# A change to a kernel

A Trainium2 kernel in Tile for eight cores. Each change is traced through the code before it is run; then its result is given, and at the end why.

## The inputs

From the reference program:

~~~python
kernel_name = 'mk_prb_d1_jaxref_r4_92c536'
~~~

The reference program's inputs, by name, type and shape, before any split over the cores:

~~~text
L0_attn_x: bfloat16 [4, 1024, 256]
L0_attn_W_qkv: bfloat16 [256, 768]
L0_attn_b_qkv: bfloat16 [768]
L0_attn_W_out: bfloat16 [256, 256]
L0_attn_b_out: bfloat16 [256]
L0_ffn_w_gate: bfloat16 [16, 256]
L0_ffn_w1_e: bfloat16 [16, 128, 256]
L0_ffn_w3_e: bfloat16 [16, 128, 256]
L0_ffn_w2_e: bfloat16 [16, 256, 128]
L0_ffn_w1_s: bfloat16 [256, 256]
L0_ffn_w3_s: bfloat16 [256, 256]
L0_ffn_w2_s: bfloat16 [256, 256]
~~~

## The kernel

This version passes the check below.

~~~python
import contextlib
import numpy as np
import ml_dtypes
import concourse.bass as bass
import concourse.tile as tile
from concourse import mybir
AF = mybir.ActivationFunctionType
OP = mybir.AluOpType
BF = mybir.dt.bfloat16
F32 = mybir.dt.float32
I32 = mybir.dt.int32
AX = mybir.AxisListType
ET = mybir.EngineType
C0 = 54.0
BMAX = 128.0
MMAX = 10.0
def input_shard_spec():
    return {"L0_attn_x": (("core_a", "core_b"), None, None)}
NCB = 128 + 4 * 128 + 8 + 64
def _tables():
    bf = ml_dtypes.bfloat16
    cb = np.zeros((128, NCB), np.float32)
    cb[:, :128] = np.eye(128)
    for gg in range(2):
        for j in range(4):
            for r in range(16):
                src = 16 * (4 * gg + j)
                cb[src + r, 128 + gg * 256 + 32 * j + r] = 1.0
                rot, sg = (r + 8, -1.0) if r < 8 else (r - 8, 1.0)
                cb[src + rot, 128 + gg * 256 + 128 + 32 * j + r] = sg
                cb[src + r, 640 + 4 * gg + j] = 1.0
                for hg in range(2):
                    g = 2 * hg + gg
                    cb[32 * j + r, 648 + g * 16 + 4 * g + j] = 1.0
    cf = np.zeros((128, 16), np.float32)
    for v in range(4):
        cf[32 * v : 32 * v + 32, v % 2] = 1.0
        cf[32 * v : 32 * v + 32, 2 + v % 2] = -1.0
        cf[32 * v + 16, 4] = -4.0 * C0
        cf[32 * v + 16, 5] = 1.0
    inv = 1.0 / 10000.0 ** (np.arange(0, 16, 2, dtype=np.float64) / 16)
    ang = np.arange(1024)[None, :] * inv[:, None]
    cos, sin = np.cos(ang), np.sin(ang)
    tb = np.zeros((128, 2, 1024), np.float32)
    for p in range(128):
        tb[p, 0] = cos[p % 8]
        tb[p, 1] = sin[p % 8]
    return cb.astype(bf), cf, tb.astype(bf)
def kernel(tc: tile.TileContext, ins: dict, outs: list) -> None:
    nc = tc.nc
    cb_np, cf_np, tb_np = _tables()
    cb_d = nc.inline_tensor(cb_np, name="cbt")
    cf_d = nc.inline_tensor(cf_np, name="cft")
    tb_d = nc.inline_tensor(tb_np, name="ropet")
    x2 = ins["L0_attn_x"][0]
    wqkv, bqkv = ins["L0_attn_W_qkv"], ins["L0_attn_b_qkv"]
    wout, bout = ins["L0_attn_W_out"], ins["L0_attn_b_out"]
    wg = ins["L0_ffn_w_gate"]
    w1e, w3e, w2e = ins["L0_ffn_w1_e"], ins["L0_ffn_w3_e"], ins["L0_ffn_w2_e"]
    w1s, w3s, w2s = ins["L0_ffn_w1_s"], ins["L0_ffn_w3_s"], ins["L0_ffn_w2_s"]
    out = outs[0]
    with contextlib.ExitStack() as es:
        cp = es.enter_context(tc.sbuf_pool(name="const", bufs=1))
        wk = es.enter_context(tc.sbuf_pool(name="work", bufs=3))
        pp = es.enter_context(tc.psum_pool(name="ps", bufs=2))
        dp = es.enter_context(tc.tile_pool(name="dram", bufs=1, space=bass.MemoryType.DRAM))
        BUFS = {"s": 2, "g": 1, "u": 1, "a0": 1, "a1": 1}
        def ps(shape, dtype, tag, name):
            return pp.tile(shape, dtype, tag=tag, bufs=BUFS[tag], name=name)
        xt = cp.tile([128, 8, 256], BF, name="xt")
        cb = cp.tile([128, NCB], BF, name="cb")
        brow = cp.tile([6, 128], BF, name="brow")
        cf = cp.tile([128, 16], F32, name="cf")
        wn = cp.tile([128, 2, 768], BF, name="wn")
        tb = cp.tile([128, 2, 1024], BF, name="tb")
        bor = cp.tile([1, 256], BF, name="bor")
        wo = cp.tile([128, 2, 256], BF, name="wo")
        w1T = cp.tile([128, 2, 18 * 128], BF, name="w1T")
        w3T = cp.tile([128, 2, 18 * 128], BF, name="w3T")
        wx = cp.tile([128, 2, 18 * 128], BF, name="wx")
        w2T = cp.tile([128, 18, 256], BF, name="w2T")
        wgT = cp.tile([128, 2, 16], BF, name="wgT")
        xrT = cp.tile([128, 2, 512], BF, name="xrT")
        tq = cp.tile([128, 2, 512], BF, name="tq")
        xo = cp.tile([128, 4, 256], BF, name="xo")
        ones = cp.tile([128, 128], BF, name="ones")
        warm = cp.tile([128, 1], F32, name="warm")
        epst = cp.tile([128, 1], F32, name="epst")
        zb = cp.tile([128, 512], BF, name="zb")
        w1f = w1e[:, :, :].rearrange("e f h -> (e f) h")
        w3f = w3e[:, :, :].rearrange("e f h -> (e f) h")
        w2f = w2e[:, :, :].rearrange("e h f -> (e h) f")
        with tc.manual_schedule(engines={ET.SP, ET.Activation, ET.Pool, ET.DVE}):
            for b in range(2):
                nc.scalar.dma_start(out=xt[:, 4 * b : 4 * b + 4, :], in_=x2[b * 512 : (b + 1) * 512, :].rearrange("(t p) c -> p t c", p=128))
            nc.gpsimd.dma_start(out=cb[:], in_=cb_d[:, :])
            nc.gpsimd.dma_start(out=brow[:], in_=bqkv[:].rearrange("(o n) -> o n", n=128))
            nc.scalar.dma_start(out=cf[:], in_=cf_d[:, :])
            nc.scalar.dma_start(out=wn[:], in_=wqkv[:, :].rearrange("(k p) n -> p k n", p=128))
            nc.scalar.dma_start(out=tb[:], in_=tb_d[:, :, :])
            nc.vector.memset(epst[:], 1e-5)
            nc.vector.memset(zb[:], 0.0)
            nc.vector.memset(ones[:], 1.0)
            nc.scalar.activation(out=warm[:], in_=epst[:], func=AF.Sqrt)
            pid = nc.partition_id()
            half = pid % 2
            own = half * 512
            nc.gpsimd.dma_start(out=tq[:], in_=tb_d[:, :, bass.ds(own, 512)])
            nc.gpsimd.dma_start(out=wo[:], in_=wout[:, :].rearrange("(k p) n -> p k n", p=128))
            nc.gpsimd.dma_start(out=bor[:], in_=bout[:].rearrange("(o n) -> o n", o=1))
            nc.gpsimd.dma_start(out=xo[:], in_=x2[bass.ds(own, 512), :].rearrange("(t p) c -> p t c", p=128))
            nc.sync.dma_start_transpose(out=xrT[:], in_=x2[bass.ds(own, 512), :])
            nc.sync.dma_start_transpose(out=wgT[:], in_=wg[:, :])
            nc.sync.dma_start_transpose(out=w1T[:, :, 2048:2304], in_=w1s[:, :])
            nc.sync.dma_start_transpose(out=w3T[:, :, 2048:2304], in_=w3s[:, :])
            nc.sync.dma_start_transpose(out=w2T[:, 16:18, :], in_=w2s[:, :])
            def swap(c0, c1):
                nc.sync.dma_start(out=wx[0:64, :, c0:c1], in_=w1T[64:128, :, c0:c1])
                nc.sync.dma_start(out=wx[64:128, :, c0:c1], in_=w3T[0:64, :, c0:c1])
            for q in range(4):
                nc.sync.dma_start_transpose(out=w1T[:, :, q * 512 : (q + 1) * 512], in_=w1f[q * 512 : (q + 1) * 512, :])
                nc.sync.dma_start_transpose(out=w3T[:, :, q * 512 : (q + 1) * 512], in_=w3f[q * 512 : (q + 1) * 512, :])
                if q == 0:
                    swap(2048, 2304)
                nc.sync.dma_start_transpose(
                    out=w2T[:, q * 4 : (q + 1) * 4, :].rearrange("p e h -> p (e h)").rearrange("p (o n) -> p o n", o=1),
                    in_=w2f[q * 1024 : (q + 1) * 1024, :],
                )
                if q > 0:
                    swap(q * 512 - 512, q * 512)
            swap(1536, 2048)
        ident = cb[:, 0:128]
        bm8 = cb[:, 640:648]
        def sel(gg, s):
            return cb[:, 128 + gg * 256 + s * 128 : 256 + gg * 256 + s * 128]
        acc = [ps([128, 512], F32, f"a{r}", f"acc{r}") for r in range(2)]
        for r in range(2):
            nc.tensor.matmul(acc[r][:], lhsT=zb[64 * r : 64 * r + 64, 0:128], rhs=zb[64 * r : 64 * r + 64, :], start=True, stop=True)
        mv = cp.tile([128, 8, 2], F32, name="mv")
        rstd = cp.tile([128, 8], F32, name="rstd")
        nmr = cp.tile([128, 8], F32, name="nmr")
        xn = cp.tile([128, 8, 256], BF, name="xn")
        xnT = cp.tile([128, 2, 1024], BF, name="xnT")
        bcol = cp.tile([128, 8], F32, name="bcol")
        with tc.manual_schedule(engines={ET.PE, ET.Activation, ET.DVE}):
            def warmup(k):
                for i in range(k):
                    nc.tensor.matmul(acc[i % 2][:], lhsT=zb[:, 0:128], rhs=zb[:], start=True, stop=True)
            warmup(28)
            pb = ps([128, 8], BF, "g", "pb")
            nc.tensor.transpose(pb[:, 0:6], brow[:], ident[0:6, 0:6])
            st = cp.tile([128, 8, 6], F32, name="st")
            def stats(i):
                nc.vector.bn_stats(out=st[:, i, :], in_=xt[:, i, :])
            def aggr(i):
                nc.vector.bn_aggr(out=mv[:, i, :], in_=st[:, i, :])
            def root(b):
                sl = slice(4 * b, 4 * b + 4)
                nc.scalar.activation(out=rstd[:, sl], in_=mv[:, sl, 1], func=AF.Sqrt, bias=epst[:])
            def norm(b):
                sl = slice(4 * b, 4 * b + 4)
                nc.vector.reciprocal(out=rstd[:, sl], in_=rstd[:, sl])
                nc.vector.scalar_tensor_tensor(out=nmr[:, sl], in0=mv[:, sl, 0], scalar=-1.0, in1=rstd[:, sl], op0=OP.mult, op1=OP.mult)
                for i in range(4 * b, 4 * b + 4):
                    nc.vector.tensor_scalar(
                        out=xn[:, i, :], in0=xt[:, i, :], scalar1=rstd[:, i : i + 1], scalar2=nmr[:, i : i + 1],
                        op0=OP.mult, op1=OP.add,
                    )
            def tpose(b):
                for k in range(2):
                    pt = ps([128, 512], BF, "gu"[k], "pt")
                    for i in range(4):
                        nc.tensor.transpose(pt[:, i * 128 : (i + 1) * 128], xn[:, 4 * b + i, k * 128 : (k + 1) * 128], ident)
                    if b == 1 and k == 0:
                        nc.vector.tensor_copy(out=xnT[:, k, b * 512 : (b + 1) * 512], in_=pt[:])
                    else:
                        nc.scalar.copy(out=xnT[:, k, b * 512 : (b + 1) * 512], in_=pt[:])
            stats(0)
            for i in range(1, 8):
                stats(i)
                aggr(i - 1)
                if i == 4:
                    root(0)
            aggr(7)
            root(1)
            nc.scalar.activation(out=warm[:], in_=rstd[:, 7:8], func=AF.Tanh)
            norm(0)
            tpose(0)
            warmup(4)
            norm(1)
            nc.vector.tensor_copy(out=bcol[:, 0:6], in_=pb[:, 0:6])
            tpose(1)
        xoT = cp.tile([128, 2, 512], BF, name="xoT")
        nc.vector.tensor_copy(out=xoT[:], in_=xnT[:, :, bass.ds(own, 512)])
        xs = cp.tile([128, 2, 512], BF, name="xs")
        nc.gpsimd.dma_start(out=xs[0:64], in_=xoT[64:128])
        nc.gpsimd.dma_start(out=xs[64:128], in_=xoT[0:64])
        Qz = cp.tile([128, 4, 2, 512], BF, name="Qz")
        Kf = cp.tile([128, 4, 1024], BF, name="Kf")
        sq = [cp.tile([128, 1536], BF, name=f"sq{h}") for h in range(2)]
        ksum = cp.tile([128, 4], F32, name="ksum")
        krs, qrs = {}, {}
        def prep_a(hg):
            kqb = wk.tile([128, 1536], BF, name="kqb", bufs=2)
            kb, qb = kqb[:, 512:1536], kqb[:, 0:512]
            kr = wk.tile([128, 2, 1024], BF, name="kr", bufs=2)
            pk = ps([128, 2, 512], F32, "s", "pk")
            for hf in range(2):
                hs = slice(hf * 512, (hf + 1) * 512)
                for k in range(2):
                    nc.tensor.matmul(pk[:, hf, :], lhsT=wn[:, k, 256 + hg * 128 : 384 + hg * 128], rhs=xnT[:, k, hs], start=(k == 0), stop=(k == 1))
                nc.scalar.activation(out=kb[:, hs], in_=pk[:, hf, :], func=AF.Identity, bias=bcol[:, 2 + hg : 3 + hg])
                nc.vector.tensor_tensor(out=kr[:, :, hs], in0=kb[:, hs].unsqueeze(1).to_broadcast([128, 2, 512]), in1=tb[:, :, hs], op=OP.mult)
            pq = ps([128, 512], F32, "g", "pq")
            for k in range(2):
                nc.tensor.matmul(pq[:], lhsT=wn[:, k, hg * 128 : (hg + 1) * 128], rhs=xoT[:, k, :], start=(k == 0), stop=(k == 1))
            nc.scalar.activation(out=qb, in_=pq[:], func=AF.Identity, bias=bcol[:, hg : hg + 1])
            qr = wk.tile([128, 2, 512], BF, name="qr", bufs=2)
            nc.vector.tensor_tensor(out=qr[:], in0=qb.unsqueeze(1).to_broadcast([128, 2, 512]), in1=tq[:], op=OP.mult)
            (nc.gpsimd if hg == 0 else nc.vector).tensor_tensor(out=sq[hg][:], in0=kqb[:], in1=kqb[:], op=OP.mult)
            krs[hg], qrs[hg] = kr, qr
        def prep_b(hg):
            kr, qr = krs[hg], qrs[hg]
            for gg in range(2):
                g = 2 * hg + gg
                pk2 = ps([128, 2, 512], F32, "s", "pk2")
                for hf in range(2):
                    hs = slice(hf * 512, (hf + 1) * 512)
                    for s in range(2):
                        nc.tensor.matmul(pk2[:, hf, :], lhsT=sel(gg, s), rhs=kr[:, s, hs], start=(s == 0), stop=(s == 1))
                nc.scalar.activation(out=Kf[:, g, :], in_=pk2[:].rearrange("p a b -> p (a b)"), func=AF.Identity, bias=cf[:, 5:6], accum_out=ksum[:, g : g + 1])
                pq2 = ps([128, 512], F32, "u", "pq2")
                for s in range(2):
                    nc.tensor.matmul(pq2[:], lhsT=sel(gg, s), rhs=qr[:, s, :], start=(s == 0), stop=(s == 1))
                Qf = wk.tile([128, 512], BF, name="Qf", bufs=2)
                nc.vector.tensor_scalar(out=Qf[:], in0=pq2[:], scalar1=cf[:, 4:5], scalar2=None, op0=OP.add)
                for jj in range(2):
                    nc.vector.tensor_scalar(out=Qz[:, g, jj, :], in0=Qf[:], scalar1=cf[:, jj : jj + 1], scalar2=None, op0=OP.mult)
        def guard():
            pn = ps([128, 12, 16], F32, "s", "pn")
            for hg in range(2):
                for i in range(12):
                    nc.tensor.matmul(pn[:, i, hg * 8 : hg * 8 + 8], lhsT=sq[hg][:, i * 128 : (i + 1) * 128], rhs=bm8, start=True, stop=True)
            mx = cp.tile([128, 2, 16], BF, name="mx")
            nc.vector.tensor_reduce(out=mx[:, 0, :], in_=pn[:, 0:4, :].rearrange("p t h -> p h t"), axis=AX.X, op=OP.max)
            nc.vector.tensor_reduce(out=mx[:, 1, :], in_=pn[:, 4:12, :].rearrange("p t h -> p h t"), axis=AX.X, op=OP.max)
            ks2 = cp.tile([128, 4], BF, name="ks2")
            kss = cp.tile([128, 4], F32, name="kss")
            nc.vector.tensor_scalar(out=kss[:], in0=ksum[:], scalar1=BMAX / MMAX / 1024.0, scalar2=None, op0=OP.mult)
            nc.vector.tensor_tensor(out=ks2[:], in0=kss[:], in1=kss[:], op=OP.mult)
            pnt = ps([16, 2, 128], BF, "s", "pnt")
            for s in range(2):
                nc.tensor.transpose(pnt[:, s, :], mx[:, s, :], ident)
            mq = cp.tile([16, 4], F32, name="mq")
            nc.vector.tensor_reduce(out=mq[:, 0:2], in_=pnt[:], axis=AX.X, op=OP.max)
            pkb = ps([16, 8], F32, "s", "pkb")
            for g in range(4):
                nc.tensor.matmul(pkb[:, 0:1], lhsT=cb[:, 648 + g * 16 : 664 + g * 16], rhs=ks2[:, g : g + 1], start=(g == 0), stop=(g == 3))
            nc.vector.tensor_tensor(out=mq[:, 2:3], in0=mq[:, 1:2], in1=pkb[:, 0:1], op=OP.max)
            nc.vector.tensor_tensor(out=mq[:, 3:4], in0=mq[:, 0:1], in1=mq[:, 2:3], op=OP.mult)
            fl = cp.tile([16, 1], BF, name="fl")
            nc.vector.tensor_scalar(out=fl[:], in0=mq[:, 3:4], scalar1=(4.0 * BMAX) ** 2, scalar2=None, op0=OP.is_lt)
            pf = ps([1, 8], F32, "s", "pf")
            nc.tensor.matmul(pf[:, 0:1], lhsT=fl[:], rhs=ones[0:16, 0:1], start=True, stop=True)
            fi = cp.tile([1, 1], I32, name="fi")
            nc.vector.tensor_copy(out=fi[:], in_=pf[:, 0:1])
            good = nc.values_load(fi[0:1, 0:1], engines=[ET.PE, ET.DVE], min_val=0, max_val=16)
            with tc.If(good < 16, preferred_fallthrough_block=False):
                true_max()
        def true_max():
            idf = wk.tile([128, 128], F32, name="idf", bufs=1)
            nc.vector.tensor_copy(out=idf[:], in_=ident)
            M = wk.tile([128, 4, 128], F32, name="M", bufs=1)
            nc.vector.memset(M[:], 0.0)
            for g in range(4):
                for j in range(4):
                    rs = slice(64 * (j // 2), 64 * (j // 2) + 64)
                    for qt in range(4):
                        sp = ps([128, 2, 512], F32, "s", "sp")
                        for hf in range(2):
                            nc.tensor.matmul(sp[:, hf, :], lhsT=Qz[rs, g, j % 2, qt * 128 : (qt + 1) * 128], rhs=Kf[rs, g, hf * 512 : (hf + 1) * 512], start=True, stop=True)
                        nc.vector.tensor_reduce(out=M[:, qt, 32 * j + 16 : 32 * j + 17], in_=sp[:].rearrange("p a b -> p (a b)"), axis=AX.X, op=OP.max)
                MT = ps([128, 512], F32, "g", "MT")
                for qt in range(4):
                    nc.tensor.transpose(MT[:, qt * 128 : (qt + 1) * 128], M[:, qt, :], idf[:])
                for jj in range(2):
                    nc.vector.scalar_tensor_tensor(out=Qz[:, g, jj, :], in0=MT[:], scalar=cf[:, 2 + jj : 3 + jj], in1=Qz[:, g, jj, :], op0=OP.mult, op1=OP.add)
        cbc = [cp.tile([128, 4, 2, 16, 32], BF, name=f"cbc{c}") for c in range(2)]
        def gate():
            pg = ps([128, 128], F32, "u", "pg")
            for i in range(4):
                for k in range(2):
                    nc.tensor.matmul(pg[:, i * 16 : (i + 1) * 16], lhsT=xrT[:, k, i * 128 : (i + 1) * 128], rhs=wgT[:, k, :], start=(k == 0), stop=(k == 1))
            for k in range(2):
                nc.tensor.matmul(pg[:, 64:80], lhsT=ones[:], rhs=wgT[:, k, :], start=(k == 0), stop=(k == 1))
            V, G = nc.vector, nc.gpsimd
            mo = cp.tile([128, 4, 2], F32, name="mo")
            nc.vector.tensor_copy(out=mo[:], in_=mv[:, bass.ds(half * 4, 4), :])
            ro = cp.tile([128, 4], F32, name="ro")
            nc.vector.tensor_copy(out=ro[:], in_=rstd[:, bass.ds(half * 4, 4)])
            pgs = cp.tile([128, 5, 16], F32, name="pgs")
            V.tensor_copy(out=pgs[:], in_=pg[:, 0:80].rearrange("p (t e) -> p t e", e=16))
            lg = cp.tile([128, 4, 16], F32, name="lg")
            G.tensor_tensor(out=lg[:], in0=pgs[:, 4:5, :].to_broadcast([128, 4, 16]), in1=mo[:, :, 0:1].to_broadcast([128, 4, 16]), op=OP.mult)
            G.tensor_tensor(out=lg[:], in0=pgs[:, 0:4, :], in1=lg[:], op=OP.subtract)
            G.tensor_tensor(out=lg[:], in0=lg[:], in1=ro[:].unsqueeze(2).to_broadcast([128, 4, 16]), op=OP.mult)
            nc.scalar.activation(out=lg[:], in_=lg[:], func=AF.Tanh, scale=0.5)
            sc = cp.tile([128, 4, 4, 4], F32, name="sc")
            scf = sc[:].rearrange("p t g e -> p (t g e)")
            G.tensor_scalar(out=scf, in0=lg[:].rearrange("p t e -> p (t e)"), scalar1=0.5, scalar2=0.5, op0=OP.mult, op1=OP.add)
            s2 = scf.rearrange("p (n a b) -> p n a b", a=2, b=2)
            hi = cp.tile([128, 16, 2], F32, name="hi")
            lo = cp.tile([128, 16, 2], F32, name="lo")
            V.tensor_tensor(out=hi[:], in0=s2[:, :, :, 0], in1=s2[:, :, :, 1], op=OP.max)
            V.tensor_tensor(out=lo[:], in0=s2[:, :, :, 0], in1=s2[:, :, :, 1], op=OP.min)
            V.tensor_tensor(out=lo[:], in0=hi[:], in1=lo[:], op=OP.add)
            gs = cp.tile([128, 4, 4], F32, name="gs")
            gsf = gs[:].rearrange("p t g -> p (t g)")
            gt1 = cp.tile([128, 16], F32, name="gt1")
            V.tensor_tensor(out=gt1[:], in0=lo[:, :, 0], in1=lo[:, :, 1], op=OP.max)
            V.tensor_tensor(out=gsf, in0=hi[:, :, 0], in1=hi[:, :, 1], op=OP.add)
            V.tensor_tensor(out=gsf, in0=gsf, in1=gt1[:], op=OP.max)
            rk = cp.tile([128, 4, 4], F32, name="rk")
            cmp_ = cp.tile([128, 4, 4], F32, name="cmp_")
            V.memset(rk[:], 0.0)
            for a in range(4):
                ga = gs[:, :, a : a + 1]
                if a > 0:
                    V.tensor_tensor(out=cmp_[:, :, 0:a], in0=ga.to_broadcast([128, 4, a]), in1=gs[:, :, 0:a], op=OP.is_gt)
                if a < 3:
                    V.tensor_tensor(out=cmp_[:, :, a + 1 : 4], in0=ga.to_broadcast([128, 4, 3 - a]), in1=gs[:, :, a + 1 : 4], op=OP.is_ge)
                V.memset(cmp_[:, :, a : a + 1], 0.0)
                V.tensor_tensor(out=rk[:], in0=rk[:], in1=cmp_[:], op=OP.add)
            al = cp.tile([128, 4, 4], F32, name="al")
            V.tensor_scalar(out=al[:], in0=rk[:], scalar1=1.5, scalar2=None, op0=OP.is_lt)
            mk = cp.tile([128, 4, 16], F32, name="mk")
            mk4 = mk[:].rearrange("p t (g e) -> p t g e", e=4)
            sp1 = cp.tile([128, 4, 4, 4], F32, name="sp1")
            G.tensor_scalar(out=sp1[:].rearrange("p t g e -> p (t g e)"), in0=scf, scalar1=1.0, scalar2=None, op0=OP.add)
            G.tensor_tensor(out=mk4, in0=sp1[:], in1=al[:].unsqueeze(3).to_broadcast([128, 4, 4, 4]), op=OP.mult)
            m8 = cp.tile([128, 4, 8], F32, name="m8")
            rep = cp.tile([128, 4, 16], F32, name="rep")
            for i in range(4):
                V.max(out=m8[:, i, :], in_=mk[:, i, :])
            V.memset(m8[:, :, 4:8], 0.0)
            for i in range(4):
                V.match_replace(out=rep[:, i, :], in_to_replace=m8[:, i, :], in_values=mk[:, i, :], imm_value=-2.0)
            cw = cp.tile([128, 4, 16], F32, name="cw")
            V.scalar_tensor_tensor(out=cw[:], in0=rep[:], scalar=-2.0, in1=sc[:].rearrange("p t g e -> p t (g e)"), op0=OP.is_equal, op1=OP.mult)
            cw4 = cw[:].rearrange("p t (g e) -> p t g e", e=4)
            V.tensor_tensor(out=cw4, in0=cw4, in1=al[:].unsqueeze(3).to_broadcast([128, 4, 4, 4]), op=OP.mult)
            ws = cp.tile([128, 4], F32, name="ws")
            V.tensor_reduce(out=ws[:], in_=cw[:], axis=AX.X, op=OP.add)
            V.tensor_scalar(out=ws[:], in0=ws[:], scalar1=1e-6, scalar2=2.0, op0=OP.add, op1=OP.mult)
            V.reciprocal(out=ws[:], in_=ws[:])
            cwb = cp.tile([128, 4, 16], BF, name="cwb")
            V.tensor_tensor(out=cwb[:], in0=cw[:], in1=ws[:].unsqueeze(2).to_broadcast([128, 4, 16]), op=OP.mult)
            cT = cp.tile([128, 2, 32], BF, name="cT")
            V.transpose(out=cT[:].rearrange("p c k -> p (c k)"), in_=cwb[:].rearrange("p t e -> p (t e)"))
            for c in range(2):
                cd = dp.tile([128, 32], BF, name=f"cd{c}")
                G.dma_start(out=cd[:], in_=cT[:, c, :])
                G.dma_start(
                    out=cbc[c][:].rearrange("p a t e k -> p (a t e k)"),
                    in_=cd[:].rearrange("r k -> (r k)").rearrange("(o n) -> o n", o=1).to_broadcast([128, 4096]),
                )
        Va = cp.tile([128, 8, 16, 17], BF, name="Va")
        nc.gpsimd.memset(Va[:, :, :, 16:17], 1.0)
        def vproj(tiles):
            for i in tiles:
                pv_ = ps([128, 256], F32, "gu"[i % 2], "pv_")
                for k in range(2):
                    nc.tensor.matmul(pv_[:], lhsT=xnT[:, k, i * 128 : (i + 1) * 128], rhs=wn[:, k, 512:768], start=(k == 0), stop=(k == 1))
                dst = Va[:, i, :, 0:16]
                src = pv_[:].rearrange("p (h d) -> p h d", d=16)
                nc.scalar.copy(out=dst, in_=src)
        xres = cp.tile([128, 4, 256], F32, name="xres")
        def residual():
            bvT = cp.tile([128, 2, 128], BF, name="bvT")
            for k in range(2):
                nc.vector.tensor_scalar(out=bvT[:, k, :], in0=ones[:], scalar1=bcol[:, 4 + k : 5 + k], scalar2=None, op0=OP.mult)
            pbo = ps([128, 256], F32, "u", "pbo")
            for k in range(2):
                nc.tensor.matmul(pbo[:], lhsT=bvT[:, k, :], rhs=wo[:, k, :], start=(k == 0), stop=False)
            nc.tensor.matmul(pbo[:], lhsT=ones[0:1, :], rhs=bor[0:1, :], start=False, stop=True)
            brd = cp.tile([128, 256], F32, name="brd")
            nc.scalar.copy(out=brd[:], in_=pbo[:])
            for i in range(4):
                nc.gpsimd.tensor_tensor(out=xres[:, i, :], in0=xo[:, i, :], in1=brd[:], op=OP.add)
        def gu_mm(gp, up, e, a, ts):
            for kk in range(4):
                for r, dst in ((0, gp), (1, up)):
                    src, w = (xoT, (w1T, w3T)[r]) if kk % 2 == r else (xs, wx)
                    rs = slice(64 * r, 64 * r + 64)
                    nc.tensor.matmul(dst[:, a, :], lhsT=w[rs, kk // 2, e * 128 : (e + 1) * 128], rhs=src[rs, kk // 2, ts], start=(kk == 0), stop=(kk == 3))
        def silu_u(gp, up, out_, shape, comb):
            t = wk.tile(shape, BF, name="t")
            nc.scalar.activation(out=t[:], in_=gp[:], func=AF.Tanh, scale=0.5)
            uc = wk.tile(shape, BF, name="uc")
            if comb is None:
                nc.vector.tensor_scalar(out=uc[:], in0=up[:], scalar1=0.5, scalar2=None, op0=OP.mult)
            else:
                nc.vector.tensor_tensor(
                    out=uc[:].rearrange("p e (a k) -> p a e k", k=32), in0=up[:].rearrange("p e (a k) -> p a e k", k=32), in1=comb, op=OP.mult
                )
            av = wk.tile(shape, BF, name="av")
            nc.vector.scalar_tensor_tensor(out=av[:], in0=t[:], scalar=1.0, in1=gp[:], op0=OP.add, op1=OP.mult)
            nc.gpsimd.tensor_tensor(out=out_, in0=av[:], in1=uc[:], op=OP.mult)
        def y_mm(h, a, ts, e):
            for r in range(2):
                rs = slice(64 * r, 64 * r + 64)
                nc.tensor.matmul(acc[r][:, 0:256], lhsT=h[rs, a, ts], rhs=w2T[rs, e, :], start=False, stop=True, skip_group_check=True)
        hsh = [cp.tile([128, 2, 256], BF, name=f"hsh{c}") for c in range(2)]
        class Shared:
            def __init__(self, c):
                self.c = c
            def first(self):
                self.gp = ps([128, 2, 256], F32, "g", "gps")
                self.up = ps([128, 2, 256], F32, "u", "ups")
                gu_mm(self.gp, self.up, 16, 0, slice(self.c * 256, (self.c + 1) * 256))
            def second(self):
                gu_mm(self.gp, self.up, 17, 1, slice(self.c * 256, (self.c + 1) * 256))
                silu_u(self.gp, self.up, hsh[self.c][:], [128, 2, 256], None)
            def third(self):
                pass
        class Group:
            def __init__(self, n):
                self.t, self.q = n // 4, n % 4
                self.ts = slice(self.t * 128, self.t * 128 + 128)
            def first(self):
                self.gp = ps([128, 4, 128], F32, "g", "gp")
                self.up = ps([128, 4, 128], F32, "u", "up")
                for a in range(2):
                    gu_mm(self.gp, self.up, 4 * self.q + a, a, self.ts)
            def second(self):
                for a in range(2, 4):
                    gu_mm(self.gp, self.up, 4 * self.q + a, a, self.ts)
                self.h = wk.tile([128, 4, 128], BF, name="h")
                silu_u(self.gp, self.up, self.h[:], [128, 4, 128], cbc[self.t // 2][:, :, self.t % 2, 4 * self.q : 4 * self.q + 4, :])
            def third(self):
                if self.q == 0:
                    for a in range(2):
                        y_mm(hsh[self.t // 2], a, slice((self.t % 2) * 128, (self.t % 2) * 128 + 128), 16 + a)
                for a in range(4):
                    y_mm(self.h, a, slice(0, 128), 4 * self.q + a)
                if self.q == 3:
                    yx = xres[:, self.t, :]
                    nc.vector.tensor_tensor(out=yx, in0=acc[0][:, 0:256], in1=yx, op=OP.add)
                    nc.vector.tensor_tensor(out=yx, in0=acc[1][:, 0:256], in1=yx, op=OP.add)
                    if self.t < 3:
                        for r in range(2):
                            nc.vector.memset(acc[r][:, 0:256], 0.0)
        mine = [cp.tile([128, 2, 256], BF, name=f"mine{c}") for c in range(2)]
        every = [cp.tile([128, 8, 512], BF, name=f"every{c}") for c in range(2)]
        on = [cp.tile([128, 2, 256], BF, name=f"on{c}") for c in range(2)]
        its = [(c, g, kt) for c in range(2) for g in range(4) for kt in range(8)]
        ptile = {}
        def scores(n):
            c, g, kt = its[n]
            s = ps([128, 2, 512], F32, "s", "s")
            for r in range(2):
                rs = slice(64 * r, 64 * r + 64)
                nc.tensor.matmul(s[:, r, :], lhsT=Kf[rs, g, kt * 128 : (kt + 1) * 128], rhs=Qz[rs, g, :, c * 256 : (c + 1) * 256], start=True, stop=True)
            return s
        def exps(n, s):
            p = wk.tile([128, 4, 256], BF, name="p", bufs=6)
            nc.scalar.activation(out=p[:].rearrange("p j q -> p (j q)"), in_=s[:].rearrange("p a b -> p (a b)"), func=AF.Exp, scale=0.25)
            ptile[n] = p
        def pvs(n):
            c, g, kt = its[n]
            p = ptile.pop(n)
            for j in range(4):
                for q in range(2):
                    o = 256 + (j * 2 + q) * 17
                    for r in range(2):
                        rs = slice(64 * r, 64 * r + 64)
                        nc.tensor.matmul(acc[r][:, o : o + 17], lhsT=p[rs, j, q * 128 : (q + 1) * 128], rhs=Va[rs, kt, 4 * g + j, :], start=False, stop=True, skip_group_check=True)
            if kt == 7:
                pa = wk.tile([128, 4, 2, 17], F32, name="pa")
                paf = pa[:].rearrange("p j q d -> p (j q d)")
                nc.vector.tensor_copy(out=paf, in_=acc[0][:, 256:392])
                if n < 63:
                    nc.vector.memset(acc[0][:, 256:392], 0.0)
                nc.vector.tensor_tensor(out=paf, in0=acc[1][:, 256:392], in1=paf, op=OP.add)
                if n < 63:
                    nc.vector.memset(acc[1][:, 256:392], 0.0)
                rl = wk.tile([128, 4, 2], F32, name="rl")
                nc.vector.reciprocal(out=rl[:], in_=pa[:, :, :, 16])
                for q in range(2):
                    nc.vector.tensor_tensor(
                        out=on[c][:, q, g * 64 : (g + 1) * 64].rearrange("p (j d) -> p j d", d=16), in0=pa[:, :, q, 0:16],
                        in1=rl[:, :, q : q + 1].to_broadcast([128, 4, 16]), op=OP.mult,
                    )
        def outproj(c):
            pt2 = ps([128, 2, 2, 128], BF, "u", "pt2")
            for q in range(2):
                for k in range(2):
                    nc.tensor.transpose(pt2[:, q, k, :], on[c][:, q, k * 128 : (k + 1) * 128], ident)
            oT = wk.tile([128, 2, 2, 128], BF, name="oT", bufs=1)
            nc.vector.tensor_copy(out=oT[:], in_=pt2[:])
            po = ps([128, 2, 256], F32, "g", "po")
            for q in range(2):
                for k in range(2):
                    nc.tensor.matmul(po[:, q, :], lhsT=oT[:, q, k, :], rhs=wo[:, k, :], start=(k == 0), stop=(k == 1))
            nc.vector.tensor_tensor(out=mine[c][:], in0=po[:], in1=xres[:, 2 * c : 2 * c + 2, :], op=OP.add)
        def send(c):
            with tc.collective(replica_groups=[list(range(8))], shared_outs=[every[c][:]], sems=1) as cc:
                (recv,) = cc.sems
                inc = cc.remote_dma_broadcast_einops(every[c][:], mine[c][:].rearrange("p q f -> p (q f)"), remote_sem=recv, repeat="R p f -> S p R f")
                cc.wait_inc(recv, inc, acquire=[every[c][:]])
            ov = out[:, :, :].rearrange("b t f -> (b t) f").rearrange("(r c q p) f -> c p r q f", r=8, c=2, q=2)
            for q in range(2):
                nc.sync.dma_start(out=ov[c][:, :, q, :], in_=every[c][:, :, q * 256 : (q + 1) * 256])
        with tc.manual_schedule(engines={ET.PE}):
            prep_a(0)
            gate()
            prep_a(1)
            warmup(3)
            prep_b(0)
            residual()
            vproj(range(0, 2))
            prep_b(1)
            vproj(range(2, 8))
        guard()
        groups = [Shared(0)] + [Group(n) for n in range(8)] + [Shared(1)] + [Group(n) for n in range(8, 16)]
        at = {}
        for m, gr in enumerate(groups):
            s0 = int(m * 3.3)
            at.setdefault(s0, []).append(gr.first)
            at.setdefault(s0 + 1, []).append(gr.second)
            s2 = s0 + 6
            if s2 % 8 == 1:
                s2 += 1
            at.setdefault(s2, []).append(gr.third)
            if m in (2, 11):
                at[s2].append(lambda c=m // 9, gr=gr: nc.gpsimd.tensor_copy(out=every[c][:, 0, 0:4], in_=gr.h[:, 0, 0:4]))
        with tc.manual_schedule(engines={ET.PE, ET.Activation}):
            exps(0, scores(0))
            for n in range(66):
                if n + 1 < 64:
                    sn = scores(n + 1)
                late = n % 8 < 2
                if 1 <= n <= 64 and not late:
                    pvs(n - 1)
                for f in at.get(n, ()):
                    f()
                if n + 1 < 64:
                    exps(n + 1, sn)
                if 1 <= n <= 64 and late:
                    pvs(n - 1)
                if n == 37:
                    outproj(0)
                    send(0)
            outproj(1)
            send(1)
~~~

## The check

Each version is built for the chip and then run in the instruction-level simulator with its race detector on. The run must end, and the outputs must be finite and agree with the reference within bounds. A version can fail by a data race, a semaphore race, a deadlock, NaN or inf, wrong values, a read of memory that it has not written, or a refusal by the build. The simulator fills memory that was never written with NaN and refuses most reads of bytes that still belong to an earlier tile. Tile gives a tile its slot at its first write; tiles of one tag take their slots in the order in which the code first writes them, while other ready work may be reordered; a deadlock over slots is found when the kernel is built.

## Change 1, to the kernel above

~~~diff
--- before.py
+++ after.py
@@ -406,10 +406,13 @@
             av = wk.tile(shape, BF, name="av")
             nc.vector.scalar_tensor_tensor(out=av[:], in0=t[:], scalar=1.0, in1=gp[:], op0=OP.add, op1=OP.mult)
             nc.gpsimd.tensor_tensor(out=out_, in0=av[:], in1=uc[:], op=OP.mult)
+        fresh = [True, True]
+        ytile = [None]
         def y_mm(h, a, ts, e):
             for r in range(2):
                 rs = slice(64 * r, 64 * r + 64)
-                nc.tensor.matmul(acc[r][:, 0:256], lhsT=h[rs, a, ts], rhs=w2T[rs, e, :], start=False, stop=True, skip_group_check=True)
+                nc.tensor.matmul(acc[r][:, 0:256], lhsT=h[rs, a, ts], rhs=w2T[rs, e, :], start=fresh[r], stop=True, skip_group_check=True)
+                fresh[r] = False
         hsh = [cp.tile([128, 2, 256], BF, name=f"hsh{c}") for c in range(2)]
         class Shared:
             def __init__(self, c):
@@ -435,21 +438,16 @@
             def second(self):
                 for a in range(2, 4):
                     gu_mm(self.gp, self.up, 4 * self.q + a, a, self.ts)
-                self.h = wk.tile([128, 4, 128], BF, name="h")
+                self.h = wk.tile([128, 4, 128], BF, name="h", bufs=5)
                 silu_u(self.gp, self.up, self.h[:], [128, 4, 128], cbc[self.t // 2][:, :, self.t % 2, 4 * self.q : 4 * self.q + 4, :])
             def third(self):
+                assert ytile[0] in (None, self.t)
+                ytile[0] = self.t
                 if self.q == 0:
                     for a in range(2):
                         y_mm(hsh[self.t // 2], a, slice((self.t % 2) * 128, (self.t % 2) * 128 + 128), 16 + a)
                 for a in range(4):
                     y_mm(self.h, a, slice(0, 128), 4 * self.q + a)
-                if self.q == 3:
-                    yx = xres[:, self.t, :]
-                    nc.vector.tensor_tensor(out=yx, in0=acc[0][:, 0:256], in1=yx, op=OP.add)
-                    nc.vector.tensor_tensor(out=yx, in0=acc[1][:, 0:256], in1=yx, op=OP.add)
-                    if self.t < 3:
-                        for r in range(2):
-                            nc.vector.memset(acc[r][:, 0:256], 0.0)
         mine = [cp.tile([128, 2, 256], BF, name=f"mine{c}") for c in range(2)]
         every = [cp.tile([128, 8, 512], BF, name=f"every{c}") for c in range(2)]
         on = [cp.tile([128, 2, 256], BF, name=f"on{c}") for c in range(2)]
@@ -474,23 +472,26 @@
                     o = 256 + (j * 2 + q) * 17
                     for r in range(2):
                         rs = slice(64 * r, 64 * r + 64)
-                        nc.tensor.matmul(acc[r][:, o : o + 17], lhsT=p[rs, j, q * 128 : (q + 1) * 128], rhs=Va[rs, kt, 4 * g + j, :], start=False, stop=True, skip_group_check=True)
+                        nc.tensor.matmul(acc[r][:, o : o + 17], lhsT=p[rs, j, q * 128 : (q + 1) * 128], rhs=Va[rs, kt, 4 * g + j, :], start=fresh[r], stop=True, skip_group_check=True)
+                        fresh[r] = False
             if kt == 7:
-                pa = wk.tile([128, 4, 2, 17], F32, name="pa")
-                paf = pa[:].rearrange("p j q d -> p (j q d)")
-                nc.vector.tensor_copy(out=paf, in_=acc[0][:, 256:392])
-                if n < 63:
-                    nc.vector.memset(acc[0][:, 256:392], 0.0)
-                nc.vector.tensor_tensor(out=paf, in0=acc[1][:, 256:392], in1=paf, op=OP.add)
-                if n < 63:
-                    nc.vector.memset(acc[1][:, 256:392], 0.0)
+                pa = wk.tile([128, 392], F32, name="pa", bufs=2)
+                lo = 0 if ytile[0] is not None else 256
+                nc.vector.tensor_copy(out=pa[:, lo:], in_=acc[0][:, lo:392])
+                nc.vector.tensor_tensor(out=pa[:, lo:], in0=acc[1][:, lo:392], in1=pa[:, lo:], op=OP.add)
+                po_ = pa[:, 256:392].rearrange("p (j q d) -> p j q d", j=4, q=2)
                 rl = wk.tile([128, 4, 2], F32, name="rl")
-                nc.vector.reciprocal(out=rl[:], in_=pa[:, :, :, 16])
+                nc.vector.reciprocal(out=rl[:], in_=po_[:, :, :, 16])
                 for q in range(2):
                     nc.vector.tensor_tensor(
-                        out=on[c][:, q, g * 64 : (g + 1) * 64].rearrange("p (j d) -> p j d", d=16), in0=pa[:, :, q, 0:16],
+                        out=on[c][:, q, g * 64 : (g + 1) * 64].rearrange("p (j d) -> p j d", d=16), in0=po_[:, :, q, 0:16],
                         in1=rl[:, :, q : q + 1].to_broadcast([128, 4, 16]), op=OP.mult,
                     )
+                if ytile[0] is not None:
+                    yx = xres[:, ytile[0], :]
+                    nc.gpsimd.tensor_tensor(out=yx, in0=pa[:, 0:256], in1=yx, op=OP.add)
+                fresh[:] = [True, True]
+                ytile[0] = None
         def outproj(c):
             pt2 = ps([128, 2, 2, 128], BF, "u", "pt2")
             for q in range(2):
@@ -524,31 +525,35 @@
         guard()
         groups = [Shared(0)] + [Group(n) for n in range(8)] + [Shared(1)] + [Group(n) for n in range(8, 16)]
         at = {}
+        ready = [0, 10, 12, 15, 19, 26, 27, 29, 32, 0, 39, 42, 45, 48, 52, 55, 58, 62]
         for m, gr in enumerate(groups):
             s0 = int(m * 3.3)
-            at.setdefault(s0, []).append(gr.first)
-            at.setdefault(s0 + 1, []).append(gr.second)
-            s2 = s0 + 6
-            if s2 % 8 == 1:
-                s2 += 1
-            at.setdefault(s2, []).append(gr.third)
+            at.setdefault(s0, []).append((gr.first, False))
+            at.setdefault(s0 + 1, []).append((gr.second, True))
+            at.setdefault(ready[m], []).append((gr.third, False))
             if m in (2, 11):
-                at[s2].append(lambda c=m // 9, gr=gr: nc.gpsimd.tensor_copy(out=every[c][:, 0, 0:4], in_=gr.h[:, 0, 0:4]))
+                f = lambda c=m // 9, gr=gr: nc.gpsimd.tensor_copy(out=every[c][:, 0, 0:4], in_=gr.h[:, 0, 0:4])
+                at[ready[m]].append((f, False))
         with tc.manual_schedule(engines={ET.PE, ET.Activation}):
             exps(0, scores(0))
-            for n in range(66):
+            for n in range(65):
                 if n + 1 < 64:
                     sn = scores(n + 1)
+                fs = at.get(n, [])
                 late = n % 8 < 2
-                if 1 <= n <= 64 and not late:
+                for f, early in fs:
+                    if early:
+                        f()
+                if n >= 1 and not late:
                     pvs(n - 1)
-                for f in at.get(n, ()):
-                    f()
+                for f, early in fs:
+                    if not early:
+                        f()
                 if n + 1 < 64:
                     exps(n + 1, sn)
-                if 1 <= n <= 64 and late:
+                if n >= 1 and late:
                     pvs(n - 1)
-                if n == 37:
+                if n == 36:
                     outproj(0)
                     send(0)
             outproj(1)
~~~

### Trace

1. Hunks in diff order.
 - `y_mm`: gains `start=fresh[r]` and then clears the flag; banks `acc[0]`, `acc[1]`, columns 0:256.
 - `Group.second`: tag `h` goes from 3 to 5 buffers.
 - `Group.third`: sets `ytile`; the two adds into `xres` and the memsets of `acc[r][:, 0:256]` go.
 - `pvs`: `start=fresh[r]`; `pa` becomes `[128, 392]` with 2 buffers; PV memsets go; a GpSimd add into `xres` arrives.
 - Schedule: a `ready` list for `third`, `second` marked early, the range becomes 65, and `outproj(0)`/`send(0)` move from `n == 37` to `n == 36`.

2. Accumulation bits. Could columns keep an old sum without the memsets? A flush happens at `kt == 7`, that is n-1 = 7, 15, ..., 63, so at n = 8, 16, ..., 64. Afterwards `fresh[:] = [True, True]`. The next matmul per bank has `start=True` and M = 128, so it covers all four quadrants. The Trainium skill's PSUM page says such a matmul clears the bits of the whole 2 KiB bank, and that a later one without the flag overwrites where the bit is clear. Thus the first write to each column range in a window overwrites and the rest add. Each PV write covers 17 columns at its own `o`, and y writes cover 0:256. The data already summed in other columns cannot be hit, because only the first matmul of a window starts. Stale sums are excluded by `start=fresh[r]`.

3. Windows of `third`, with n = 8k+1 to 8k+8. At n%8 == 0 `late` is true, so a `third` at that n runs before `pvs(n-1)`.
 - 9..16: m1, m2, m3 at 10, 12, 15, all t = 0.
 - 17..24: m4 at 19, t = 0.
 - 25..32: m5 to m8 at 26, 27, 29, 32, t = 1.
 - 33..40: m10 at 39, t = 2.
 - 41..48: 42, 45, 48, t = 2.
 - 49..56: 52, 55, t = 3.
 - 57..64: 58, 62, t = 3.
 The assertion `ytile[0] in (None, self.t)` holds, and every flush adds to the right row of `xres`. In window 1..8 `ytile` is None, so `lo = 256` and unwritten y columns are not read.

4. The flush itself. `tensor_copy` reads `acc[0]` from PSUM; the following `tensor_tensor` has one PSUM input, `acc[1]`, and one SBUF input. The GpSimd add has only `pa` and `xres`, both SBUF float32, so no PSUM operand reaches GpSimd. Operands are legal.

5. Is `h` written before `third`? `s0 = int(m * 3.3)` gives 3, 6, 9, 13, 16, 19, 23, 26 for m1 to m8, with `second` at s0+1 = 4, 7, 10, 14, 17, 20, 24, 27; `third` comes at 10, 12, 15, 19, 26, 27, 29, 32. For m10 to m17 `second` is at 34, 37, 40, 43, 47, 50, 53, 57 and `third` at 39, 42, 45, 48, 52, 55, 58, 62. All follow. At most three `h` tiles are open (for example m6, m7, m8 at n = 27), below five slots. `hsh[1]` is written at n = 30 and first used at 39.

6. Space. `pa` grows from 3 x 544 = 1632 to 2 x 1568 = 3136 bytes per partition; `h` grows by 2 x 1024 = 2048. The growth is 3552 bytes, too small to call for a full sum.

7. Data for `outproj(0)` at n = 36. The last chunk-0 flush is at n = 32, after `pvs(31)`, so `on[0]` is complete; `xres` rows 0 and 1 have their last adds at n = 24 and n = 32. The data are there.

8. Slots for `outproj(0)` at n = 36. It writes `pt2 = ps([128, 2, 2, 128], BF, "u", "pt2")` and then `po` in tag `"g"`. `BUFS` gives `"g": 1, "u": 1`. Who holds these slots at that trip? For m = 11, 11 * 3.3 = 36.3, so s0 = 36. m = 11 is `Group(9)` (m10 is `Group(8)`). Its `first` sits in `at[36]` and is not early; it runs in the second `fs` loop at n = 36, writing `self.gp` in `"g"` and `self.up` in `"u"` through `gu_mm` for a = 0, 1. Its `second`, with the matmuls for a = 2, 3 and `silu_u`, is in `at[37]`.

9. Order on the PE at n = 36: `scores(37)`, `pvs(35)` (36 % 8 = 4, not late), `first` of m11, then the transposes into `pt2`. Only at n = 37 come the rest of `gp`/`up`. The block is `tc.manual_schedule(engines={ET.PE, ET.Activation})`, so the PE keeps this code order. `pt2` needs the only `"u"` slot, held by `up`. `up` is released after all its accessors: the a = 2, 3 matmuls on the PE, which stand behind the `pt2` transposes, and the VectorE read in `silu_u`, which depends on them. The cycle is: transposes into `pt2` wait for release of `up`; release of `up` waits for matmuls behind the transposes.

10. Can anything break that cycle? The slot is taken at the first write, and `up` is first written in `first` at n = 36, before `pt2`. The two names share tag `"u"` explicitly, so no second slot exists. In the earlier schedule, `outproj(0)` at n = 37 came after `second` of m11 at n = 37, and the next `first` (m12) was at 39, so the slot was free. Moving it one trip earlier removed exactly that. No line between `first` and `outproj(0)` finishes `up`.

11. Remaining place: the final `outproj(1)` follows `second` of m17 at n = 57, so it finds both tags free. `range(65)` still includes `pvs(63)` at n = 64.

12. Weighing: accumulation, windows and operands hold up. The slot cycle on tag `"u"` at n = 36 is certain on every schedule, since the PE order is fixed, and it would be met during the build before any value is computed. A deadlock is expected.

Verdict before the run: it deadlocks (chance of passing: 3 in 100).

### Result

The version deadlocked.

~~~text
concourse.bass_interp.DeadlockException: Deadlock detected!
Tile pt2_2196 (needed by I-2197, InstMatmult from kernel.py::499) is waiting for a slot of tag 'u' of pool 'ps' (bufs=1); all of that tag's slots are held by up_2177.
If the tiles on a line above must be live at the same time, raise bufs= for their tag or give some of them another tag.
Core 0, ins I-2198, InstMatmult from kernel.py::499 deadlocked waiting for instruction I-2197, InstMatmult from kernel.py::499 to start in instruction I-2198
Core 0, ins I-2199, InstMatmult from kernel.py::499 deadlocked waiting for instruction I-2198, InstMatmult from kernel.py::499 to start in instruction I-2199
Core 0, ins I-2202, InstTensorCopy from kernel.py::501 deadlocked waiting for instruction I-2198, InstMatmult from kernel.py::499 to complete in instruction I-2202
Core 0, ins I-2202, InstTensorCopy from kernel.py::501 deadlocked waiting for instruction I-2200, InstMatmult from kernel.py::499 to complete in instruction I-2202
Core 0, ins I-2202, InstTensorCopy from kernel.py::501 deadlocked waiting for instruction I-2199, InstMatmult 
~~~

## Trying a fix

Steps 8 to 10 found it: `pt2_2196`, first written by I-2197, waits for the one slot of tag `'u'` (bufs=1), held by `up_2177`, the `up` of `Group(9)`. The repair must place `outproj(0)` between one group's `second` and the next `first`; trip 35 does, without undoing the advance.

~~~diff
--- before.py
+++ after.py
@@ -554,5 +554,5 @@
                 if n >= 1 and late:
                     pvs(n - 1)
-                if n == 36:
+                if n == 35:
                     outproj(0)
                     send(0)
~~~

`Group(8)` runs `first` at 33 and `second` at 34; `Group(9)` starts at 36. At the end of trip 35 both single slots can drain without later PE work. The chunk-0 flush at 32 and both `xres` rows precede it, and `every[0]` was first written at 12. The other `outproj` follows `second` at 57. A fault hidden behind the deadlock, in the bit handling or the larger buffers, remains possible; the recount shows none. Chance of passing: 88 in 100.

The patched version passed the check.

The run confirms that `outproj(0)` finds both one-slot tags free at n = 35, and that nothing the deadlock had hidden fails the check; the patched version was not run on a chip. The patch cures the fault. It gives up only trip 36 as the place and keeps the move ahead of 37. Moving the call was not the only possible kind of repair, as "must" above suggests: the message also offers another tag, which was not tried. `outproj(1)` needs no mending. The flags, windows and buffer counts passed together, and no run tested one of them alone.

## Why change 1 failed

Rule (the message names the slot and its holder, and the code gives `BUFS` and the order): a one-slot tag frees only after every accessor of its tile, and under `manual_schedule` the PE keeps code order. The PE may therefore not make the first write of a tile of that tag while PE accesses of the tag's earlier tile still stand behind that write.

In the passing kernel `outproj(0)` ran at n = 37, after the `second` of m = 11 in the same trip and before the `first` of m = 12 at 39.

On a chip. The build stops while the instructions are being ordered, so no program exists and nothing reaches a chip.

The trace in hindsight. The cause was reached: steps 8 to 10 decided it, by placing `outproj(0)` between the `first` and the `second` of m = 11 on a one-slot tag.

Recounted, the `s0` list, the windows of `third`, at most three open `h` tiles, and 1504 + 2048 = 3552 bytes of growth all hold. No second fault was named, and none appeared.

To carry over. When a call that allocates from a one-slot PSUM tag is moved in a manually ordered PE stream, list at that exact trip which tile of the tag is half written, and whether its remaining matmuls are emitted only afterwards.
